# A change to a kernel

A Trainium2 kernel in raw Bass. Each change is traced through the code before it is run; then its result is given, and at the end why.

## The inputs

From the reference program:

~~~python
kernel_name = 'mk_seq_postln_d1_jaxref_r4_790da4'
~~~

The reference program's inputs, by name, type and shape:

~~~text
L0_attn_x: float32 [2, 2048, 256]
L0_attn_norm_w: float32 [256]
L0_attn_norm_b: float32 [256]
L0_attn_in_proj_w: float32 [1024, 256]
L0_attn_conv_w: float32 [512, 1, 4]
L0_attn_conv_b: float32 [512]
L0_attn_x_proj_w: float32 [33, 512]
L0_attn_dt_w: float32 [512, 1]
L0_attn_dt_b: float32 [512]
L0_attn_A_log: float32 [512, 16]
L0_attn_D_skip: float32 [512]
L0_attn_out_proj_w: float32 [256, 512]
L0_ffn_router_w: float32 [256, 8]
L0_ffn_router_b: float32 [8]
L0_ffn_w1: float32 [8, 256, 1024]
L0_ffn_b1: float32 [8, 1024]
L0_ffn_w2: float32 [8, 1024, 256]
L0_ffn_b2: float32 [8, 256]
~~~

## The kernel

This version passes the check below. Parts that the changes do not touch are left out, as marked.

~~~python
from contextlib import ExitStack
import concourse.bass as bass
from concourse import mybir
F32 = mybir.dt.float32
BF16 = mybir.dt.bfloat16
U32 = mybir.dt.uint32
ALU = mybir.AluOpType
ACT = mybir.ActivationFunctionType
P = 128
DIM = 256
DI = 512
DG = DI // P
KD = DIM // P
NST = 16
TAPS = 4
BATCH, SEQ = 2, 2048
TOK = BATCH * SEQ
NT = TOK // P
SEC = 512
QT = SEC // P
NB = NST // QT
STEPS = NB * DG
TPB = SEQ // P
XR = 12
EXPERTS, HID, CAP = 8, 1024, 640
SLOTS = EXPERTS * CAP
ST = CAP // P
HG = HID // P
HALF = CAP // 2
ROW = DIM + 2
EPS = 1e-5
FAR = 1.0e6
LEAD = QT + 2
BACK = LEAD + QT
RT = 10
LAG = 5
FT = 4
SCAN0 = STEPS
U0 = 2 * STEPS
# ... lines 40 to 45 left out
def past(n):
    return n + 1
def build(nc, x, norm_w, norm_b, in_w, conv_w, conv_b, xp_w, dt_w, dt_b, a_log, d_skip, out_w,
          router_w, router_b, w1, b1, w2, b2, out):
    with ExitStack() as ctx:
        scope = [ctx]
        def sb(name, shape, dt=F32):
            return scope[0].enter_context(nc.sbuf_tensor(name, shape, dt))
        def sem(name):
            return ctx.enter_context(nc.semaphore(name))
        b_rows = nc.dram_tensor("b_rows", [NT // QT, NST, SEC], F32, kind="Internal").ap()
        slot_rows = nc.dram_tensor("slot_rows", [SLOTS, ROW], F32, kind="Internal").ap()
        y_rows = nc.dram_tensor("y_rows", [TOK, DIM], F32, kind="Internal").ap()
        banks = ctx.enter_context(nc.psum_tensor("banks", [P, 8, 512], F32))
        hT_ps = [banks[:, 2, :], banks[:, 3, :]]
        front_a, front_b = banks[:, 4, :], banks[:, 5, :]
# ... lines 62 to 104 left out
        sz = sb("sz", [P, RT, DG, P])
# ... lines 106 to 112 left out
        b_bc = sb("b_bc", [P, 2, NB, SEC])
# ... lines 114 to 182 left out
        z_psum = sem("z_psum")
        halo_in = sem("halo_in")
        xi_done = sem("xi_done")
        conv_psum = sem("conv_psum")
        sz_done = sem("sz_done")
        xct_done = sem("xct_done")
        xc_done = sem("xc_done")
        xp_psum = sem("xp_psum")
        xp_done = sem("xp_done")
        b_stored = sem("b_stored")
        b_loaded = sem("b_loaded")
# ... lines 194 to 200 left out
        u_ready = sem("u_ready")
# ... lines 202 to 209 left out
        y_done = sem("y_done")
# ... lines 211 to 218 left out
        y_stored = sem("y_stored")
# ... lines 220 to 261 left out
        out_st = [sem("out_st_even"), sem("out_st_odd")]
        def apart(eng):
            eng.nop(nofuse=True)
        SPANS = {"A": (0, NT),
                 "B": (1, NT + 1),
                 "F": (2, NT + 2),
                 "L": (LEAD - 1, NT + LEAD - 1),
                 "C": (LEAD, NT + LEAD),
                 "E": (LEAD + 1, NT + LEAD + 1),
                 "D": (BACK, NT + BACK),
                 "R": (BACK + 1, NT + BACK + 1)}
        def phases(names):
            ends = sorted({n for s in names for n in SPANS[s]})
            return [(a, b, [s for s in names if SPANS[s][0] <= a and b <= SPANS[s][1]])
                    for a, b in zip(ends, ends[1:])]
        def tcol(t):
            return bass.ds((t % QT) * P, P)
        block = ctx.enter_context(nc.Block())
        @block.sync
        def _(sp):
            def load_expert(e, k):
                sp.dma_start(w1_sb[k][:, :, :], w1[e].rearrange("(k p) n -> p k n", p=P)).then_inc(w_in[k], 16)
                sp.dma_start(w2_sb[k][:, :, :], w2[e].rearrange("(g p) n -> p g n", p=P)).then_inc(w_in[k], 16)
# ... lines 285 to 301 left out
            for first, last, stages in phases("ABLDR"):
                with sp.Fori(first, last) as i:
                    t, b, c1, p, q = i, i - 1, i - LEAD + 1, i - BACK, i - BACK - 1
                    if "A" in stages:
# ... lines 306 to 308 left out
                        sp.dma_start(x_ring[:, (t + 1) % XR, :],
                                     x.rearrange("(t p) d -> t p d", p=P)[(t + 1) % NT, :, :])\
                            .then_inc(x_loaded, 16)
                    if "R" in stages:
                        sp.wait_ge(x1_done, past(q + 1))
                        sp.dma_start(y_rows.rearrange("(t p) d -> t p d", p=P)[q, :, :],
                                     x1_tile[:, :]).then_inc(y_stored, 16)
                    if "B" in stages:
                        sp.wait_ge(xp_done, past(3 * (b + 1)))
                        sp.dma_start(b_rows[b // QT, :, tcol(b)], bt_tile[1:1 + NST, :]).then_inc(b_stored, 16)
                    if "L" in stages:
                        sp.wait_ge(b_stored, 16 * QT * (c1 // QT + 1) + 16)
                        apart(sp)
                        sp.wait_ge(u_ready, STEPS * c1 + U0 - STEPS)
                        sp.dma_start(b_bc[:, c1 % 2, :, :].rearrange("p n t -> p (n t)"),
                                     b_rows.rearrange("s n t -> (s n t)").rearrange("(c r) -> c r", r=NB * SEC)[c1, :]
                                     .partition_broadcast(P)).then_inc(b_loaded, 16)
            sp.wait_ge(scattered, 32 * NT + 16)
            sp.wait_ge(y_stored, 16 * NT + 16)
            for k in range(2):
                sp.dma_start(xg[:, k], slot_rows.rearrange("(e t p) c -> e p t c", p=P, t=ST)[k])\
# ... lines 330 to 345 left out
            for s in range(NT // FT):
                sp.wait_ge(fo_done, FT * (s + 1))
                sp.dma_start(out_v[s], yo[:, s % 2]).then_inc(out_st[s % 2], 16)
                if s + 2 < NT // FT:
                    sp.dma_start(yt[:, s % 2], y_v[s + 2]).then_inc(yt_in[s % 2], 16)
            sp.wait_ge(out_st[0], 16 * (NT // FT // 2))
            sp.wait_ge(out_st[1], 16 * (NT // FT // 2))
        @block.gpsimd
        def _(pool):
# ... lines 355 to 383 left out
            def make_u(c, k):
                j, g = k // DG, k % DG
                if k == 0:
                    pool.wait_ge(dx_done, past(QT * (c // QT) + QT))
                    pool.wait_ge(b_loaded, 16 * (c + 1))
                pool.wait_ge(scans_done, STEPS * c + k - 3 + SCAN0)
                apart(pool)
                pool.tensor_tensor(u[:, k % 4, :], dx[:, (c // QT) % 2, g, :], b_bc[:, c % 2, j, :],
                                   ALU.mult).then_inc(u_ready, 1)
            def make_delta(f, c, scanning):
                pool.wait_ge(sprelu_done, past(f + 1))
                pool.wait_ge(spln_done, f + 1)
                if scanning:
                    pool.wait_ge(scans_done, STEPS * QT * (c // QT) + SCAN0)
                apart(pool)
                pool.tensor_tensor(delta[:, (f // QT) % 2, :, tcol(f)], sp_ln[:, :, :], sp_relu[:, :, :],
                                   ALU.add).then_inc(delta_done, 1)
            def make_dx(f):
                pool.wait_ge(delta_done, past(f + 1))
                pool.wait_ge(xc_done, past(f + 1))
                apart(pool)
                pool.tensor_tensor(dx[:, (f // QT) % 2, :, tcol(f)], delta[:, (f // QT) % 2, :, tcol(f)],
                                   xc[:, f % RT, :, :], ALU.mult).then_inc(dx_done, 1)
            def number_rows(q):
                pool.wait_ge(scattered, 32 * q + 16)
                apart(pool)
                pool.tensor_copy(rows[:, :, DIM + 1], token_no[:, bass.ds(q, 1)].to_broadcast([P, 2]))\
                    .then_inc(ids_done, 1)
            def dispatch(q, k):
                if k == 0:
                    pool.wait_ge(slot_done, q + 1)
                    pool.wait_ge(gate_done, past(q + 1))
                    pool.wait_ge(x1_copied, past(q + 1))
                    pool.wait_ge(ids_done, q + 1)
                apart(pool)
                pool.indirect_dma_start(
                    slot_rows[:, :], bass.IndirectOffsetOnAxis(ap=slot[:, k:k + 1], axis=0),
                    rows[:, k, :], None, bounds_check=SLOTS - 1, oob_is_err=False).then_inc(scattered, 16)
            for first, last, stages in phases("FCR"):
                with pool.Fori(first, last) as i:
                    f, c, q = i - 2, i - LEAD, i - BACK - 1
                    for k in range(STEPS):
                        if "C" in stages:
                            make_u(c, k)
                        if "F" in stages and k == 2:
                            make_delta(f, c, "C" in stages)
                        if "F" in stages and k == 5:
                            make_dx(f)
                        if "R" in stages and k == 8:
                            number_rows(q)
                        if "R" in stages and k in (14, 15):
                            dispatch(q, k - 14)
            pool.wait_ge(scattered, 32 * NT + 16)
            pool.wait_ge(y_stored, 16 * NT + 16)
            pool.dma_start(b2_bc[:, :, :].rearrange("p e d -> p (e d)"),
                           b2.rearrange("e d -> (e d)").partition_broadcast(P)).then_inc(added, 16)
            def add_rows(e, k):
                pool.wait_ge(added, 16 * ST * e + 16)
                pool.sem_inc(landed, 1)
                apart(pool)
                pool.wait_ge(gidx_done, e + 1)
                for t in range(ST):
                    pool.wait_ge(eow_done, past(ST * e + t + 1))
                    apart(pool)
                    pool.indirect_dma_start(
                        y_rows[:, :], bass.IndirectOffsetOnAxis(ap=gidx[:, k, t:t + 1], axis=0), eo_w[:, k, t, :],
                        None, bounds_check=TOK - 1, oob_is_err=False, compute_op=ALU.add).then_inc(added, 16)
# ... lines 451 to 462 left out
        def _(act):
            for count, credit in ((scans_done, SCAN0), (u_ready, U0), (hT_psum, HT0), (acc_done, ACC0),
                                  (carry_saved, CARRY0), (acc_zeroed, ACCZ0), (gelu_done, GEL0), (eob_done, EOB0),
                                  (b_stored, 16), (y_stored, 16)):
                act.sem_inc(count, credit)
            for count in (xc_done, y_done, sz_done, yT_psum, z_psum, conv_psum, xi_done, dx_done, dt_psum, delta_done,
                          gate_done, down_psum, xp_done, pos_done, lg_done, sprelu_done, xgT_done, xnT_psum, o_psum,
                          x1_done, x1_copied, gexp_done, cnt_psum, taken_done, eow_done, landed, r_done, x1T_done,
# ... lines 471 to 479 left out
            def decay(c, k):
                j, g = k // DG, k % DG
                if k == 0:
                    act.wait_ge(delta_done, past(QT * (c // QT) + QT))
                act.wait_ge(scans_done, STEPS * c + k - 3 + SCAN0)
                act.activation(decays[k % 4], delta[:, (c // QT) % 2, g, :], ACT.Exp,
                               scale=nega[:, bass.ds((c % QT) * NB + j, 1), g]).then_inc(decay_ready, 1)
            def clear_acc(p):
                act.wait_ge(acct_done, p + 1)
                act.activation(acc[:, (p // QT) % 2, p % QT, :], zero[:, 0:1].to_broadcast([P, DI]), ACT.Copy)\
                    .then_inc(acc_zeroed, 1)
            def front_inverse_std(t):
                act.wait_ge(mv1_done, t + 1)
                apart(act)
                act.activation(veps[:, 0:1], mv[:, 0, 1:2], ACT.Ln, bias=eps[:, 0:1]).then_inc(veps1_done, 1)
                act.wait_ge(veps1_done, t + 1)
                act.activation(rstd[:, 0:1], veps[:, 0:1], ACT.Exp, scale=-0.5).then_inc(rstd1_done, 1)
            def back_inverse_std(p):
                act.wait_ge(mv2_done, p + 1)
                apart(act)
                act.activation(veps2[:, :], mv2[:, 1:2], ACT.Ln, bias=eps[:, 0:1]).then_inc(veps2_done, 1)
                act.wait_ge(veps2_done, p + 1)
                act.activation(rstd2[:, :], veps2[:, :], ACT.Exp, scale=-0.5).then_inc(rstd2_done, 1)
            def take_xnT(t):
                act.wait_ge(xnT_psum, past(t + 1))
                act.wait_ge(z_psum, past(t))
                for k in range(KD):
                    act.activation(xnT[:, k, :], front_a[:, k * P:(k + 1) * P], ACT.Identity,
                                   bias=nb_sb[:, k:k + 1], scale=nw_sb[:, k:k + 1]).then_inc(xnT_done, 1)
            def take_xi(t):
                act.wait_ge(xi_psum, t + 1)
                act.wait_ge(conv_psum, past(t))
                act.wait_ge(xi_done, past(2 * t))
                act.activation(xi[:, :, 0:TAPS - 1], halo[:, t // TPB, :, :], ACT.Copy).then_inc(halo_in, 1)
                ps = front_b.rearrange("p (g t) -> p g t", g=DG)
                act.activation(xi[:, :, TAPS - 1:], ps, ACT.Copy).then_inc(xi_done, 1)
                act.wait_ge(halo_in, t + 1)
                apart(act)
                act.activation(halo[:, t // TPB, :, :], ps[:, :, P - TAPS + 1:P], ACT.Copy).then_inc(xi_done, 1)
            def take_z_xc(t, back, p):
                act.wait_ge(z_psum, past(t + 1))
                if back:
                    act.wait_ge(y_done, past(p + 1))
                act.activation(sz[:, t % RT, :, :], front_a.rearrange("p (g t) -> p g t", g=DG),
                               ACT.Silu).then_inc(sz_done, 1)
                act.wait_ge(conv_psum, past(t + 1))
                act.wait_ge(xc_done, past(t))
                for g in range(DG):
                    act.activation(xc_tile[:, g, :], front_b[:, g * P:(g + 1) * P], ACT.Silu,
                                   bias=cb_sb[:, g:g + 1]).then_inc(xct_done, 1)
                act.preload_act_table_set("natural_log_exp_and_others")
            def keep_xc(b, back, q):
                act.wait_ge(xct_done, DG * (b + 1))
                if back:
                    act.wait_ge(yT_psum, past(q + 1))
                act.activation(xc[:, b % RT, :, :], xc_tile[:, :, :], ACT.Copy).then_inc(xc_done, 1)
            def take_xp(t):
                act.wait_ge(xp_psum, t + 1)
                act.wait_ge(b_stored, 16 * t + 16)
                act.activation(bt_tile[:, :], front_a[0:1 + NST, 0:P], ACT.Copy).then_inc(xp_done, 1)
                act.wait_ge(dt_psum, past(t))
                act.activation(xp0[0:1, :], front_a[0:1, 0:P], ACT.Copy).then_inc(xp_done, 1)
                act.activation(c_sb[:, (t // QT) % 3, t % QT, :], front_a[:, P:P + NST], ACT.Copy)\
                    .then_inc(xp_done, 1)
            def softplus_part(b, n):
                v = front_b.rearrange("p (g t) -> p g t", g=DG)
                if n == 0:
                    act.wait_ge(dt_psum, past(b + 1))
                    act.wait_ge(delta_done, past(b))
                    act.activation(sp_ln[:, :, :], v, ACT.Abs).then_inc(spabs_done, 1)
                if n == 1:
                    act.activation(sp_relu[:, :, :], v, ACT.Relu).then_inc(sprelu_done, 1)
                if n == 2:
                    act.wait_ge(spabs_done, b + 1)
                    act.activation(sp_ln[:, :, :], sp_ln[:, :, :], ACT.Exp, scale=-1.0).then_inc(spexp_done, 1)
                if n == 3:
                    act.wait_ge(spexp_done, b + 1)
                    act.activation(sp_ln[:, :, :], sp_ln[:, :, :], ACT.Ln, bias=1.0).then_inc(spln_done, 1)
            def fill_rows(q):
                act.wait_ge(x1_done, past(q + 1))
                act.wait_ge(scattered, 32 * q + 16)
                act.activation(rows[:, :, 0:DIM],
                               x1_tile[:, :].rearrange("p (a d) -> p a d", a=1).to_broadcast([P, 2, DIM]), ACT.Copy)\
                    .then_inc(x1_copied, 1)
            def take_x1T(q):
                act.wait_ge(x1T_psum, past(q + 1))
                act.activation(x1T[:, :, :].rearrange("p k t -> p (k t)"), back_a[:, 0:KD * P], ACT.Copy)\
                    .then_inc(x1T_done, 1)
            def gate_exps(p):
                act.wait_ge(negmax_done, p + 1)
                act.wait_ge(gate_done, past(p))
                act.activation(gexp[:, :], logits[:, :], ACT.Exp, bias=negmax[:, 0:1], accum_out=gden[:, 0:1])\
                    .then_inc(gexp_done, 1)
                act.activation(gtop[:, :], top8[:, 0:2], ACT.Exp, bias=negmax[:, 0:1]).then_inc(gexp_done, 1)
# ... lines 574 to 576 left out
            for first, last, stages in phases("ABCDR"):
                with act.Fori(first, last) as i:
                    t, c, p, q = i, i - LEAD, i - BACK, i - BACK - 1
                    for k in range(STEPS):
                        if "C" in stages:
                            decay(c, k)
                        if "B" in stages and k == 0:
                            keep_xc(t - 1, "R" in stages, q)
                        if "R" in stages and k == 3:
                            fill_rows(q)
                        if "R" in stages and k == 4:
                            take_x1T(q)
                        if "A" in stages and k == 6:
                            take_xnT(t)
                        if "R" in stages and k == 8:
                            gate_exps(q)
                        if "A" in stages and k == 9:
                            take_xi(t)
                        if "B" in stages and k == 10:
                            if "C" in stages:
                                act.wait_ge(acc_done, QT * NST * (c // QT) + ACC0)
                            take_xp(t - 1)
                        if "D" in stages and k == 11:
# ... lines 600 to 604 left out
                            softplus_part(t - 1, k - 11)
                        if "A" in stages and k == 14:
                            front_inverse_std(t + 1)
                        if "D" in stages and k == 15:
                            back_inverse_std(p)
                    if "A" in stages:
                        take_z_xc(t, "D" in stages, p)
            def gelu(e, k):
                act.wait_ge(down_psum, past(ST * e))
                for m in range(HG):
                    act.wait_ge(up_psum, HG * e + m + 1)
                    pair = banks[:, 2 * (m % 2):2 * (m % 2) + 2, 0:HALF]
                    act.activation(hid[:, m, :].rearrange("p (a b) -> p a b", a=2), pair, ACT.Gelu,
                                   bias=b1_sb[:, e, m:m + 1]).then_inc(gelu_done, 1)
            act.wait_ge(scattered, 32 * NT + 16)
            with act.Fori(0, EXPERTS // 2) as pair:
                e = 2 * pair
# ... lines 622 to 633 left out
        def _(pe):
            pe.wait_ge(masks_made, 8)
            def state_sums(c, k):
                j, tt = k // DG, k % DG
                if tt == 0:
                    pe.wait_ge(scans_done, STEPS * c + DG * (j + 1) + SCAN0)
                pe.wait_ge(acc_done, STEPS * c + k - 1 + ACC0)
                for g in range(DG):
                    mm = pe.transpose(hT_ps[k % 2][:, g * P:(g + 1) * P], h[:, j % 2, g, tt * P:(tt + 1) * P],
                                      ident[:, :])
                mm.then_inc(hT_psum, 1)
            def x_norm_T(t):
                pe.wait_ge(xn_done, t + 1)
                pe.wait_ge(sz_done, past(t))
                for k in range(KD):
                    mm = pe.transpose(front_a[:, k * P:(k + 1) * P], xn[:, k * P:(k + 1) * P], ident[:, :])
                mm.then_inc(xnT_psum, 1)
            def project_in(half, bank, m):
                for k in range(KD):
                    mm = pe.matmul(bank[:, m * P:(m + 1) * P],
                                   in_sb[:, k, half * DI + m * P:half * DI + (m + 1) * P], xnT[:, k, :],
                                   start=(k == 0), stop=(k == KD - 1))
                return mm
            def convolve(g):
                for j in range(TAPS):
                    mm = pe.matmul(front_b[:, g * P:(g + 1) * P], conv_diag[:, g, j, :], xi[:, g, j:j + P],
                                   start=(j == 0), stop=(j == TAPS - 1))
                return mm
            def project_x(b):
                pe.wait_ge(xnT_done, KD * (b + 1))
                pe.wait_ge(xct_done, DG * (b + 1))
                for g in range(DG):
                    pe.matmul(front_a[0:1 + NST, 0:P], xp_sb[:, g, 0:1 + NST], xc_tile[:, g, :],
                              start=(g == 0), stop=(g == DG - 1))
                for g in range(DG):
                    mm = pe.matmul(front_a[:, P:P + NST], xc_tile[:, g, :], xp_sb[:, g, 1 + NST:],
                                   start=(g == 0), stop=(g == DG - 1))
                mm.then_inc(xp_psum, 1)
            def project_dt(t):
                pe.wait_ge(xp_done, past(3 * (t + 1)))
                for g in range(DG):
                    mm = pe.matmul(front_b[:, g * P:(g + 1) * P], dt_sb[:, g * P:(g + 1) * P], xp0[:, :],
                                   start=True, stop=True)
                mm.then_inc(dt_psum, 1)
            def y_channels(p):
                pe.wait_ge(acct_done, p + 1)
                pe.wait_ge(x1T_done, past(p))
                for g in range(DG):
                    pe.matmul(back_a[:, g * P:(g + 1) * P], acc_tile[:, g * P:(g + 1) * P], ident[:, :],
                              start=True, stop=False)
                    mm = pe.matmul(back_a[:, g * P:(g + 1) * P], skip_diag[:, g, :],
                                   xc[:, p % RT, g, :], start=False, stop=True)
                mm.then_inc(yT_psum, 1)
            def project_out(p, g0, g1):
                for g in range(g0, g1):
                    mm = pe.matmul(back_b[:, 0:DIM], y_tile[:, g, :], out_sb[:, g, :],
                                   start=(g == 0), stop=(g == DG - 1))
                return mm
            def x1_T(p):
                pe.wait_ge(x1_done, past(p + 1))
                for k in range(KD):
                    mm = pe.transpose(back_a[:, k * P:(k + 1) * P], x1_tile[:, k * P:(k + 1) * P], ident[:, :])
                mm.then_inc(x1T_psum, 1)
            def route(p):
                pe.wait_ge(x1T_done, past(p + 1))
                pe.wait_ge(r_done, past(p + 1))
                for k in range(KD):
                    mm = pe.matmul(back_b[:, 0:EXPERTS], x1T[:, k, :], rw_sb[:, k, :],
                                   start=(k == 0), stop=(k == KD - 1))
                mm.then_inc(lg_psum, 1)
            def count(p):
                pe.wait_ge(mask_done, p + 1)
                pe.matmul(back_b[:, 0:EXPERTS], upper_b[:, :], mask_b[:, :], start=True, stop=True)
                pe.matmul(back_b[:, EXPERTS:2 * EXPERTS], ones_b[:, :], mask_b[:, :], start=True, stop=True)\
                    .then_inc(cnt_psum, 1)
            for first, last, stages in phases("ABCDR"):
                with pe.Fori(first, last) as i:
                    t, b, c, p, q = i, i - 1, i - LEAD, i - BACK, i - BACK - 1
                    for k in range(STEPS):
                        if "C" in stages:
                            state_sums(c, k)
                        if "A" in stages and k == 0:
                            x_norm_T(t)
                        if "A" in stages and k == 1:
                            pe.wait_ge(xnT_done, KD * (t + 1))
                            if "B" in stages:
                                pe.wait_ge(xct_done, DG * t)
# ... lines 721 to 726 left out
                            project_in(0, front_b, 3).then_inc(xi_psum, 1)
                        if "D" in stages and k == 3:
                            y_channels(p)
                        if "R" in stages and k == 4:
                            count(q)
                        if "B" in stages and k == 4:
                            if "A" in stages:
# ... lines 734 to 736 left out
                            if "A" in stages:
                                pe.wait_ge(xi_done, past(2 * (t + 1)))
                            project_dt(b)
                        if "D" in stages and k == 6:
                            pe.wait_ge(y_done, past(p + 1))
                            pe.wait_ge(pos_done, past(2 * p))
                            project_out(p, 0, 2)
                        if "D" in stages and k == 7:
                            project_out(p, 2, DG).then_inc(o_psum, 1)
                        if "A" in stages and k == 8:
                            pe.wait_ge(xi_done, past(2 * (t + 1)))
# ... lines 748 to 756 left out
                        if "A" in stages and k == 9:
                            convolve(2)
                            convolve(3).then_inc(conv_psum, 1)
                        if "A" in stages and k == 10:
                            if "B" in stages:
# ... lines 762 to 764 left out
                        if "A" in stages and k == 11:
                            project_in(1, front_a, 2)
                            project_in(1, front_a, 3).then_inc(z_psum, 1)
                        if "D" in stages and k == 13:
                            x1_T(p)
                        if "D" in stages and k == 15:
                            route(p)
            def gathered_T(e, k, kd):
                if kd == 0:
                    pe.wait_ge(xg_in[k], 8 * (e - k) + 16)
                pe.wait_ge(xgT_done, past(KD * e + kd))
                for t in range(ST):
                    mm = pe.transpose(banks[:, 6:8, :].rearrange("p a b -> p (a b)")[:, t * P:(t + 1) * P],
                                      xg[:, k, t, kd * P:(kd + 1) * P], ident[:, :])
                mm.then_inc(xgT_psum, 1)
            def expert(e, k, following):
# ... lines 781 to 793 left out
                for t in range(ST):
# ... lines 795 to 798 left out
                    mm.then_inc(down_psum, 1)
            pe.wait_ge(scattered, 32 * NT + 16)
            gathered_T(0, 0, 0)
            gathered_T(0, 0, 1)
# ... lines 803 to 809 left out
        def _(dve):
            def scan_step(c, k):
                j, g = k // DG, k % DG
                if g == 0:
                    dve.wait_ge(hT_psum, DG * (NB * c + j) - 4 + HT0)
                    dve.wait_ge(carry_saved, NB * c + j - 1 + CARRY0)
                dve.wait_ge(u_ready, STEPS * c + k + 1 + U0)
                dve.wait_ge(decay_ready, STEPS * c + k + 1)
                dve.tensor_tensor_scan(h[:, j % 2, g, :], decays[k % 4], u[:, k % 4, :],
                                       carry[:, c // TPB, bass.ds((c % QT) * NB + j, 1), g],
                                       ALU.mult, ALU.add).then_inc(scans_done, 1)
            def save_carry(c, j):
                dve.wait_ge(scans_done, STEPS * c + DG * (j + 1) + SCAN0)
                apart(dve)
                dve.tensor_copy(carry[:, c // TPB, bass.ds((c % QT) * NB + j, 1), :]
                                .rearrange("p a g -> p (a g)"), h[:, j % 2, :, SEC - 1])\
                    .then_inc(carry_saved, 1)
            def add_state(c, k):
                j, tt = k // DG, k % DG
                n = STEPS * c + k
                if k == 0:
                    dve.wait_ge(acc_zeroed, QT * (c // QT) - QT + ACCZ0)
                    dve.wait_ge(xp_done, past(3 * QT * (c // QT) + 3 * QT))
                dve.wait_ge(hT_psum, n + 1 + HT0)
                dve.wait_ge(acc_done, n - 3 + ACC0)
                a = acc[:, (c // QT) % 2, tt, :]
                dve.scalar_tensor_tensor(out=a, in0=hT_ps[tt % 2],
                                         scalar=c_sb[:, (c // QT) % 3, tt, bass.ds((c % QT) * NB + j, 1)],
                                         in1=a, op0=ALU.mult, op1=ALU.add).then_inc(acc_done, 1)
            def take_acc(p):
                dve.wait_ge(acc_done, QT * NST * (p // QT) + QT * NST + ACC0)
                dve.wait_ge(yT_psum, past(p))
                apart(dve)
                dve.tensor_copy(acc_tile[:, :], acc[:, (p // QT) % 2, p % QT, :]).then_inc(acct_done, 1)
            def front_stats(t):
                dve.wait_ge(x_loaded, 16 * (t + 1))
                dve.bn_stats(stat[:, 0, :], x_ring[:, t % XR, :]).then_inc(st1_done, 1)
            def front_mean(t):
                dve.wait_ge(st1_done, t + 1)
                apart(dve)
                dve.bn_aggr(mv[:, 0, :], stat[:, 0, :]).then_inc(mv1_done, 1)
            def front_norm(t):
                dve.wait_ge(rstd1_done, t + 1)
                dve.wait_ge(xnT_psum, past(t))
                dve.tensor_scalar(xn[:, :], x_ring[:, t % XR, :], mv[:, 0, 0:1], rstd[:, 0:1],
                                  ALU.subtract, ALU.mult).then_inc(xn_done, 1)
            def gate_y(p):
                dve.wait_ge(yT_psum, past(p + 1))
                dve.wait_ge(o_psum, past(p))
                dve.tensor_tensor(y_tile[:, :, :], back_a.rearrange("p (g t) -> p g t", g=DG),
                                  sz[:, p % RT, :, :], ALU.mult).then_inc(y_done, 1)
            def residual(p):
                dve.wait_ge(o_psum, past(p + 1))
                dve.wait_ge(x1_done, past(p))
                dve.scalar_tensor_tensor(out=r_tile[:, :], in0=x_ring[:, p % XR, :], scalar=2.0,
                                         in1=back_b[:, 0:DIM], op0=ALU.mult, op1=ALU.add)\
                    .then_inc(r_done, 1)
            def residual_stats(p):
                dve.wait_ge(r_done, past(p + 1))
                dve.bn_stats(stat2[:, :], r_tile[:, :]).then_inc(st2_done, 1)
            def residual_mean(p):
                dve.wait_ge(st2_done, p + 1)
                apart(dve)
                dve.bn_aggr(mv2[:, :], stat2[:, :]).then_inc(mv2_done, 1)
            def norm_x1(p):
                dve.wait_ge(rstd2_done, p + 1)
                dve.wait_ge(y_stored, 16 * p + 16)
                dve.wait_ge(x1_copied, past(p))
                dve.wait_ge(x1T_psum, past(p))
                dve.tensor_scalar(x1_tile[:, :], r_tile[:, :], mv2[:, 0:1], rstd2[:, 0:1],
                                  ALU.subtract, ALU.mult).then_inc(x1_done, 1)
            def choose(q, part):
                if part == 0:
                    dve.wait_ge(lg_psum, q + 1)
                    dve.wait_ge(gexp_done, past(2 * q))
                    dve.tensor_tensor(logits[:, :], back_b[:, 0:EXPERTS], rb_sb[:, :], ALU.add)\
                        .then_inc(lg_done, 1)
                if part == 1:
                    dve.wait_ge(lg_done, past(q + 1))
                    apart(dve)
                    dve.max(top8[:, :], logits[:, :]).then_inc(top_done, 1)
                if part == 2:
                    dve.wait_ge(top_done, q + 1)
                    apart(dve)
                    dve.max_index(idx8[:, :], top8[:, :], logits[:, :]).then_inc(idx_done, 1)
                    dve.tensor_scalar(negmax[:, :], top8[:, 0:1], -1.0, None, ALU.mult).then_inc(negmax_done, 1)
                if part == 3:
                    dve.wait_ge(idx_done, q + 1)
                    dve.tensor_copy(idxf[:, :], idx8[:, 0:2]).then_inc(idxf_done, 1)
                if part == 4:
                    dve.wait_ge(idxf_done, q + 1)
                    for k in range(2):
                        dve.tensor_scalar(choice[:, k, :], iota8[:, :], idxf[:, k:k + 1], None, ALU.is_equal)\
                            .then_inc(choice_done, 1)
                if part == 5:
                    dve.wait_ge(choice_done, 2 * (q + 1))
                    dve.wait_ge(cnt_psum, past(q))
                    dve.tensor_tensor(mask_b[:, :], choice[:, 0, :], choice[:, 1, :], ALU.add)\
                        .then_inc(mask_done, 1)
            def gate_weights(q, part):
                if part == 0:
                    dve.wait_ge(gexp_done, past(2 * q + 2))
                    dve.reciprocal(grec[:, :], gden[:, :]).then_inc(grec_done, 1)
                if part == 1:
                    dve.wait_ge(grec_done, q + 1)
                    dve.wait_ge(scattered, 32 * q + 16)
                    dve.tensor_scalar(rows[:, :, DIM], gtop[:, :], grec[:, 0:1], None, ALU.mult)\
                        .then_inc(gate_done, 1)
            def place(q, part):
                if part == 0:
                    dve.wait_ge(cnt_psum, past(q + 1))
                    dve.wait_ge(taken_done, past(q))
                    dve.tensor_tensor(pos[:, :], back_b[:, 0:EXPERTS], taken[:, :], ALU.add)\
                        .then_inc(pos_done, 1)
                if part == 1:
                    dve.wait_ge(pos_done, past(2 * q + 1))
                    dve.tensor_tensor(taken[:, :], back_b[:, EXPERTS:2 * EXPERTS], taken[:, :], ALU.add)\
                        .then_inc(pos_done, 1)
                if part == 2:
                    dve.wait_ge(pos_done, past(2 * q + 2))
                    dve.tensor_tensor(pick[:, :, :], choice[:, :, :],
                                      pos[:, :].rearrange("p (a e) -> p a e", a=1).to_broadcast([P, 2, EXPERTS]),
                                      ALU.mult).then_inc(taken_done, 1)
                if part == 3:
                    dve.wait_ge(taken_done, past(q + 1))
                    dve.tensor_reduce(posk[:, :], pick[:, :, :], mybir.AxisListType.X, ALU.add)\
                        .then_inc(pick_done, 1)
                if part == 4:
                    dve.wait_ge(pick_done, q + 1)
                    dve.scalar_tensor_tensor(out=slotf[:, :], in0=idxf[:, :], scalar=float(CAP), in1=posk[:, :],
                                             op0=ALU.mult, op1=ALU.add).then_inc(slotf_done, 1)
                    dve.tensor_scalar(over[:, :], posk[:, :], float(CAP), FAR, ALU.is_ge, ALU.mult)\
                        .then_inc(over_done, 1)
                if part == 5:
                    dve.wait_ge(slotf_done, q + 1)
                    dve.wait_ge(over_done, q + 1)
                    dve.wait_ge(scattered, 32 * q + 16)
                    dve.tensor_tensor(slot[:, :], slotf[:, :], over[:, :], ALU.add).then_inc(slot_done, 1)
# ... lines 948 to 963 left out
            for first, last, stages in phases("ACEDR"):
                with dve.Fori(first, last) as i:
                    t, c, p, q = i, i - LEAD, i - BACK, i - BACK - 1
                    for k in range(STEPS):
                        if "C" in stages:
                            scan_step(c, k)
                        if "R" in stages and k == 0:
                            norm_x1(q)
                        if "A" in stages and k == 1:
                            front_norm(t)
                        if "R" in stages and k in (5, 6, 7):
                            choose(q, 2 * (k - 5))
                        if "D" in stages and k == 5:
                            take_acc(p)
                        if "D" in stages and k == 9:
                            gate_y(p)
                        if "R" in stages and k in (10, 11, 12):
                            place(q, 2 * k - 19)
                        if "R" in stages and k == 13:
                            gate_weights(q, 1)
                        if "A" in stages and k == 11:
                            front_stats(t + 1)
                        if "D" in stages and k == 13:
                            residual_stats(p)
                        if "E" in stages and k < LAG:
                            add_state(c - 1, k + STEPS - LAG)
                        if "C" in stages and k >= LAG:
                            add_state(c, k - LAG)
                        if "E" in stages and k == 0:
                            save_carry(c - 1, NB - 1)
                        if "C" in stages and k >= DG and k % DG == 0:
                            save_carry(c, k // DG - 1)
                        if "R" in stages and k in (5, 6, 7):
                            choose(q, 2 * (k - 5) + 1)
                        if "R" in stages and k in (9, 10, 11):
                            place(q, 2 * (k - 9))
                        if "R" in stages and k == 12:
                            gate_weights(q, 0)
                        if "A" in stages and k == 11:
                            front_mean(t + 1)
                        if "D" in stages and k == 12:
                            residual(p)
                        if "D" in stages and k == 13:
                            residual_mean(p)
            def take_gathered(e, k):
                dve.wait_ge(xg_in[k], 8 * (e - k) + 16)
                dve.wait_ge(landed, past(e))
                dve.tensor_copy(gidx[:, k, :], xg[:, k, :, ROW - 1]).then_inc(gidx_done, 1)
                for kd in range(KD):
                    dve.wait_ge(xgT_psum, KD * e + kd + 1)
                    dve.tensor_copy(xgT[:, k, kd, :],
                                    banks[:, 6:8, :].rearrange("p a b -> p (a b)")[:, 0:CAP])\
                        .then_inc(xgT_done, 1)
            def weigh(e, k, following):
                if following:
                    take_gathered(e + 1, 1 - k)
                dve.wait_ge(landed, past(e))
                dve.wait_ge(eow_done, past(ST * e))
                for t in range(ST):
                    dve.wait_ge(down_psum, past(ST * e + t + 1))
                    dve.tensor_tensor(eo[:, t, :], banks[:, 4 + (ST * k + t) % 2, 0:DIM], b2_bc[:, e, :],
                                      ALU.add).then_inc(eob_done, 1)
                    dve.wait_ge(eob_done, ST * e + t + 1 + EOB0)
                    dve.tensor_scalar(eo_w[:, k, t, :], eo[:, t, :], xg[:, k, t, DIM:DIM + 1], None, ALU.mult)\
                        .then_inc(eow_done, 1)
# ... lines 1029 to 1052 left out
_INS = ["x", "norm_w", "norm_b", "in_proj_w", "conv_w", "conv_b", "x_proj_w", "dt_w", "dt_b", "A_log", "D_skip",
        "out_proj_w", "router_w", "router_b", "w1", "b1", "w2", "b2"]
def kernel(**inputs):
# ... lines 1056 to 1061 left out
    for name in _INS:
# ... lines 1063 to 1076 left out
        args.append(nc.dram_tensor(f"in_{name}_dram", a.shape, _mybir.dt.from_np(a.dtype), kind="ExternalInput").ap())
    out = nc.dram_tensor("out_0_dram", (TOK, DIM), F32, kind="ExternalOutput").ap()
# ... lines 1079 to 1082 left out
~~~

## The check

Each version is built for the chip and then run in the instruction-level simulator with its race detector on. The run must end, and the outputs must be finite and agree with the reference within bounds. A version can fail by a data race, a semaphore race, a deadlock, NaN or inf, wrong values, a read of memory that it has not written, or a refusal by the build. The simulator fills memory that was never written with NaN and refuses most reads of bytes that still belong to an earlier tile.

## Change 1, to the kernel above

~~~diff
--- before.py
+++ after.py
@@ -269,7 +269,8 @@
                  "C": (LEAD, NT + LEAD),
                  "E": (LEAD + 1, NT + LEAD + 1),
                  "D": (BACK, NT + BACK),
-                 "R": (BACK + 1, NT + BACK + 1)}
+                 "R": (BACK + 1, NT + BACK + 1),
+                 "S": (BACK + 2, NT + BACK + 2)}
         def phases(names):
             ends = sorted({n for s in names for n in SPANS[s]})
             return [(a, b, [s for s in names if SPANS[s][0] <= a and b <= SPANS[s][1]])
@@ -309,6 +310,13 @@
                         sp.dma_start(x_ring[:, (t + 1) % XR, :],
                                      x.rearrange("(t p) d -> t p d", p=P)[(t + 1) % NT, :, :])\
                             .then_inc(x_loaded, 16)
+                    if "L" in stages:
+                        sp.wait_ge(b_stored, 16 * QT * (c1 // QT + 1) + 16)
+                        apart(sp)
+                        sp.wait_ge(u_ready, STEPS * c1 + U0 - STEPS)
+                        sp.dma_start(b_bc[:, c1 % 2, :, :].rearrange("p n t -> p (n t)"),
+                                     b_rows.rearrange("s n t -> (s n t)").rearrange("(c r) -> c r", r=NB * SEC)[c1, :]
+                                     .partition_broadcast(P)).then_inc(b_loaded, 16)
                     if "R" in stages:
                         sp.wait_ge(x1_done, past(q + 1))
                         sp.dma_start(y_rows.rearrange("(t p) d -> t p d", p=P)[q, :, :],
@@ -316,13 +324,6 @@
                     if "B" in stages:
                         sp.wait_ge(xp_done, past(3 * (b + 1)))
                         sp.dma_start(b_rows[b // QT, :, tcol(b)], bt_tile[1:1 + NST, :]).then_inc(b_stored, 16)
-                    if "L" in stages:
-                        sp.wait_ge(b_stored, 16 * QT * (c1 // QT + 1) + 16)
-                        apart(sp)
-                        sp.wait_ge(u_ready, STEPS * c1 + U0 - STEPS)
-                        sp.dma_start(b_bc[:, c1 % 2, :, :].rearrange("p n t -> p (n t)"),
-                                     b_rows.rearrange("s n t -> (s n t)").rearrange("(c r) -> c r", r=NB * SEC)[c1, :]
-                                     .partition_broadcast(P)).then_inc(b_loaded, 16)
             sp.wait_ge(scattered, 32 * NT + 16)
             sp.wait_ge(y_stored, 16 * NT + 16)
             for k in range(2):
@@ -419,20 +420,20 @@
                 pool.indirect_dma_start(
                     slot_rows[:, :], bass.IndirectOffsetOnAxis(ap=slot[:, k:k + 1], axis=0),
                     rows[:, k, :], None, bounds_check=SLOTS - 1, oob_is_err=False).then_inc(scattered, 16)
-            for first, last, stages in phases("FCR"):
+            for first, last, stages in phases("FCRS"):
                 with pool.Fori(first, last) as i:
                     f, c, q = i - 2, i - LEAD, i - BACK - 1
                     for k in range(STEPS):
                         if "C" in stages:
                             make_u(c, k)
-                        if "F" in stages and k == 2:
+                        if "S" in stages and k in (0, 1):
+                            dispatch(q - 1, k)
+                        if "F" in stages and k == 3:
                             make_delta(f, c, "C" in stages)
-                        if "F" in stages and k == 5:
+                        if "F" in stages and k == 6:
                             make_dx(f)
                         if "R" in stages and k == 8:
                             number_rows(q)
-                        if "R" in stages and k in (14, 15):
-                            dispatch(q, k - 14)
             pool.wait_ge(scattered, 32 * NT + 16)
             pool.wait_ge(y_stored, 16 * NT + 16)
             pool.dma_start(b2_bc[:, :, :].rearrange("p e d -> p (e d)"),
@@ -516,14 +517,14 @@
                 act.wait_ge(halo_in, t + 1)
                 apart(act)
                 act.activation(halo[:, t // TPB, :, :], ps[:, :, P - TAPS + 1:P], ACT.Copy).then_inc(xi_done, 1)
-            def take_z_xc(t, back, p):
-                act.wait_ge(z_psum, past(t + 1))
+            def take_z_xc(b, back, q):
+                act.wait_ge(z_psum, past(b + 1))
                 if back:
-                    act.wait_ge(y_done, past(p + 1))
-                act.activation(sz[:, t % RT, :, :], front_a.rearrange("p (g t) -> p g t", g=DG),
+                    act.wait_ge(y_done, past(q + 1))
+                act.activation(sz[:, b % RT, :, :], front_a.rearrange("p (g t) -> p g t", g=DG),
                                ACT.Silu).then_inc(sz_done, 1)
-                act.wait_ge(conv_psum, past(t + 1))
-                act.wait_ge(xc_done, past(t))
+                act.wait_ge(conv_psum, past(b + 1))
+                act.wait_ge(xc_done, past(b))
                 for g in range(DG):
                     act.activation(xc_tile[:, g, :], front_b[:, g * P:(g + 1) * P], ACT.Silu,
                                    bias=cb_sb[:, g:g + 1]).then_inc(xct_done, 1)
@@ -580,15 +581,19 @@
                     for k in range(STEPS):
                         if "C" in stages:
                             decay(c, k)
-                        if "B" in stages and k == 0:
+                        if "R" in stages and k == 2:
+                            back_inverse_std(q)
+                        if "B" in stages and k == 3:
+                            take_z_xc(t - 1, "R" in stages, q)
+                        if "B" in stages and k == 4:
                             keep_xc(t - 1, "R" in stages, q)
-                        if "R" in stages and k == 3:
-                            fill_rows(q)
                         if "R" in stages and k == 4:
                             take_x1T(q)
+                        if "R" in stages and k == 5:
+                            fill_rows(q)
                         if "A" in stages and k == 6:
                             take_xnT(t)
-                        if "R" in stages and k == 8:
+                        if "R" in stages and k == 9:
                             gate_exps(q)
                         if "A" in stages and k == 9:
                             take_xi(t)
@@ -605,10 +610,6 @@
                             softplus_part(t - 1, k - 11)
                         if "A" in stages and k == 14:
                             front_inverse_std(t + 1)
-                        if "D" in stages and k == 15:
-                            back_inverse_std(p)
-                    if "A" in stages:
-                        take_z_xc(t, "D" in stages, p)
             def gelu(e, k):
                 act.wait_ge(down_psum, past(ST * e))
                 for m in range(HG):
@@ -714,6 +715,8 @@
                             state_sums(c, k)
                         if "A" in stages and k == 0:
                             x_norm_T(t)
+                        if "R" in stages and k == 0:
+                            route(q)
                         if "A" in stages and k == 1:
                             pe.wait_ge(xnT_done, KD * (t + 1))
                             if "B" in stages:
@@ -727,7 +730,7 @@
                             project_in(0, front_b, 3).then_inc(xi_psum, 1)
                         if "D" in stages and k == 3:
                             y_channels(p)
-                        if "R" in stages and k == 4:
+                        if "R" in stages and k == 5:
                             count(q)
                         if "B" in stages and k == 4:
                             if "A" in stages:
@@ -737,11 +740,11 @@
                             if "A" in stages:
                                 pe.wait_ge(xi_done, past(2 * (t + 1)))
                             project_dt(b)
-                        if "D" in stages and k == 6:
+                        if "D" in stages and k == 7:
                             pe.wait_ge(y_done, past(p + 1))
                             pe.wait_ge(pos_done, past(2 * p))
                             project_out(p, 0, 2)
-                        if "D" in stages and k == 7:
+                        if "D" in stages and k == 8:
                             project_out(p, 2, DG).then_inc(o_psum, 1)
                         if "A" in stages and k == 8:
                             pe.wait_ge(xi_done, past(2 * (t + 1)))
@@ -767,8 +770,6 @@
                             project_in(1, front_a, 3).then_inc(z_psum, 1)
                         if "D" in stages and k == 13:
                             x1_T(p)
-                        if "D" in stages and k == 15:
-                            route(p)
             def gathered_T(e, k, kd):
                 if kd == 0:
                     pe.wait_ge(xg_in[k], 8 * (e - k) + 16)
@@ -967,23 +968,23 @@
                     for k in range(STEPS):
                         if "C" in stages:
                             scan_step(c, k)
-                        if "R" in stages and k == 0:
+                        if "R" in stages and k == 1:
                             norm_x1(q)
                         if "A" in stages and k == 1:
                             front_norm(t)
-                        if "R" in stages and k in (5, 6, 7):
-                            choose(q, 2 * (k - 5))
                         if "D" in stages and k == 5:
                             take_acc(p)
+                        if "R" in stages and k in (6, 7, 8):
+                            choose(q, 2 * (k - 6))
                         if "D" in stages and k == 9:
                             gate_y(p)
                         if "R" in stages and k in (10, 11, 12):
-                            place(q, 2 * k - 19)
-                        if "R" in stages and k == 13:
-                            gate_weights(q, 1)
+                            place(q, 2 * (k - 10))
                         if "A" in stages and k == 11:
                             front_stats(t + 1)
-                        if "D" in stages and k == 13:
+                        if "R" in stages and k == 13:
+                            gate_weights(q, 0)
+                        if "D" in stages and k == 14:
                             residual_stats(p)
                         if "E" in stages and k < LAG:
                             add_state(c - 1, k + STEPS - LAG)
@@ -993,17 +994,17 @@
                             save_carry(c - 1, NB - 1)
                         if "C" in stages and k >= DG and k % DG == 0:
                             save_carry(c, k // DG - 1)
-                        if "R" in stages and k in (5, 6, 7):
-                            choose(q, 2 * (k - 5) + 1)
-                        if "R" in stages and k in (9, 10, 11):
-                            place(q, 2 * (k - 9))
-                        if "R" in stages and k == 12:
-                            gate_weights(q, 0)
+                        if "R" in stages and k in (6, 7, 8):
+                            choose(q, 2 * (k - 6) + 1)
+                        if "R" in stages and k in (10, 11, 12):
+                            place(q, 2 * (k - 10) + 1)
                         if "A" in stages and k == 11:
                             front_mean(t + 1)
-                        if "D" in stages and k == 12:
+                        if "R" in stages and k == 13:
+                            gate_weights(q, 1)
+                        if "D" in stages and k == 13:
                             residual(p)
-                        if "D" in stages and k == 13:
+                        if "D" in stages and k == 14:
                             residual_mean(p)
             def take_gathered(e, k):
                 dve.wait_ge(xg_in[k], 8 * (e - k) + 16)
~~~

### Trace

1. Hunks in order.
- SPANS gains `"S": (BACK + 2, NT + BACK + 2)`, that is 12 to NT+12 with BACK = 10 and NT = 32.
- SP: the "L" block (`b_bc`, `b_loaded`) moves ahead of "R" and "B".
- Pool: `dispatch` moves from R k=14,15 to S k=0,1 with q-1; `make_delta` 2→3, `make_dx` 5→6.
- ACT: `take_z_xc` is renamed to (b, back, q). It moves from the end of trip t to k=3 of the next trip (`sz`, `xc_tile`, banks `front_a`, `front_b`). `back_inverse_std` goes from D k=15 to R k=2, `keep_xc` to 4, `fill_rows` to 5, `gate_exps` to 9.
- PE: `route` goes from D k=15 to R k=0, `count` 4→5, `project_out` 6,7→7,8.
- DVE: `norm_x1` 0→1, `choose` to 6..8, `place` to 10..12, `gate_weights` to 13, `residual` to 13, stats and mean to 14.

2. SP. At i=5, c1=0 and L needs `b_stored` 16·4·1+16 = 80, so blocks 0..3; block 3 is stored at i=4, before this trip. At i=9, c1=4 needs blocks 0..7, the last stored at i=8. Could L wait on its own trip's B? The need is at most b=i-2, so no. The other wait, `STEPS * c1 + U0 - STEPS`, asks for u of c1-2 = i-7, made by Pool in trip i-1; it also frees the `b_bc` half being rewritten. Blocks cannot mix their increments, since `take_xp` waits on `b_stored` for every earlier block before the next B source is written.

3. Pool. First S trip: i=12, q=1, so `dispatch(0, k)`; last: i=43, q-1=31, in a phase with S alone. All 64 scatters are issued before `scattered, 32 * NT + 16`. The operands `rows` and `slot` of q-1 are held longer now; does the next trip overwrite them? `fill_rows(q)`, `number_rows(q)`, `gate_weights(q, 1)` and `place(q, 5)` each wait `scattered` 32q+16, which with the 16 of Pool's first DMA on it, the fill of `slot_rows`, means all scatters through q-1. Dispatch's own waits name values made in the previous trip (`slot_done` at DVE k=12, `gate_done` at k=13, `x1_copied` at ACT k=5). `fill_rows` at ACT k=5 waits on Pool k=0,1, which does not need that ACT position.

4. `make_dx(f)` with f=i-2 needs `xc_done, past(f + 1)`; `keep_xc(i-2)` ran in trip i-1 at k=4. `make_delta` needs `spln_done` of f, from trip i-1's softplus. `make_u(c, 0)` needs dx through 4(c//4)+3; at c%4=0 that is c+3 = i-3, made in trip i-1. These close.

5. `take_z_xc(t - 1, "R" in stages, q)`. b=i-1 and q=i-11 differ by 10=RT, so `sz[b % RT]` is slot q%10; the line `act.wait_ge(y_done, past(q + 1))` covers its reader `gate_y(q)`, in trip i-1. At i=1..10 without R, b=0..9 touch fresh slots. Last: b=31 at i=32, where R is present. Banks: z stays in `front_a` into the next trip, and `x_norm_T(t)` waits `sz_done, past(t)`, t copies plus credit. Convolution stays in `front_b`, and `project_in(0, front_b, …)` is behind `xct_done, DG * t`. `xc_tile` is safe: `xc_done, past(b)` covers `keep_xc(b-1)`, and `conv_psum` of b comes after `project_x(b-1)` on PE, whose matmuls complete in program order per the Trainium skill's TensorE page.

6. `keep_xc` at k=4 follows on ACT and waits `xct_done, DG * (b + 1)`, so the read-after-write has its semaphore; slot b%10 is released by `yT_psum, past(q + 1)`. The Silu is followed by the same preload of the ln/exp set.

7. Deadlock, trip boundary. PE's `x1_T(p)` at k=13 of trip i-1 waits on `norm_x1`, now DVE k=1 of trip i. That needs ACT k=2, `back_inverse_std(q)`, whose `mv2_done` comes from DVE k=14 of i-1. Do these need PE beyond 13? DVE k=0 needs `hT_psum` 16c-4, state 11 of c-1, already issued; `add_state(c-1, 11)` likewise. ACT k=0..2 has only decays first. So PE proceeds; its states 14 and 15 need adds 12 and 13, at DVE k=1 and k=2, after `norm_x1`. No cycle.

8. Trip i onward. PE k=0: scan 3 (DVE k=3), `sz_done` (ACT k=3), `x1T_done` for `route(q)` (ACT k=4). Those ACT points need z and conv of trip i-1 and `x1_T` of trip i-1. DVE k=4 needs state 15 of c-1, met. DVE k=6 `choose(q, 0)` needs route, PE k=0. ACT k=6 needs x_norm_T, PE k=0. PE k=3 needs add 1 (DVE k=6) and `take_acc` (DVE k=5). DVE k=8 needs state 3; its mask feeds `count` at PE k=5. DVE k=9 `gate_y` needs PE k=3. ACT k=9 `gate_exps` needs `negmax` from DVE k=7.

9. DVE k=10 `place(q, 0)` needs `count`, PE k=5, which needs add 3 (DVE k=8). PE k=7 needs `y_done` (DVE k=9), `pos_done, past(2 * p)` (place part 1, DVE k=10) and add 5 (DVE k=10). DVE k=12 needs state 7, issued ahead of project_out. PE k=8 needs scan 11; project_out stands ahead of the convolution. DVE k=13's residual stands after scan 13 and needs PE k=8. `project_dt`'s exact k and some waits of lines 734 to 736 and 748 to 756 are left out; for k=5, 6 or 7 it needs ACT k=10, which needs `xp_psum` (PE k=4) and scan 6. No cycle in the printed lines.

10. Bank `back_b`: route waits `r_done, past(q + 1)`, so the residual read is over; count is behind `mask_done`, after logits were read; project_out is behind both place reads. Bank `back_a`: y_channels waits `x1T_done, past(p)`; `x1_T` waits x1 of p, after gate_y. These order each PE write against the other engine's read, as the skill's PSUM page demands by bank.

11. DVE part order. choose: 0,1 at k=6; 2,3 at 7; 4,5 at 8. place: 0,1; 2,3; 4,5 at 10 to 12. Each part waits its producer's semaphore (`pos_done, past(2 * q + 1)`, `pick_done`, `slotf_done`), so adjacency adds no stale read. `gate_weights` 0 then 1 goes through `grec_done`. Residual (late in k=13) precedes stats and mean at k=14, which wait `r_done` and `st2_done`.

12. `x_ring`: the load of i+1 reuses block i-11's slot, whose residual is still in trip i-1; the SP wait is in left-out lines 306 to 308, untouched.

13. The changes keep every count, index and release consistent. The riskiest new access is the delayed read of `front_a` and `front_b` across the trip boundary, closed by `sz_done, past(t)` and `xct_done, DG * t`. The forecast is a pass, with residual doubt over the left-out PE waits.

Verdict before the run: it passes the check (chance of passing: 87 in 100).

### Result

The version failed with a semaphore race.

~~~text
SemaphoreRace: SP (I-162) increments semaphore 128:b_loaded from 16 to 32 and is not ordered after Pool (I-7308)'s wait for it >= 16, which can be met by SP (I-162) (incremented it to 16) and also by this update: on hardware the wait may pass after either.
~~~

## Trying a fix

Pool's wait for 16 is `pool.wait_ge(b_loaded, 16 * (c + 1))` in `make_u(0, 0)`; the increment from 16 to 32 is SP's load with c1=1, at i=6. Its `u_ready` wait asks for 16+32-16=32, exactly the credit U0, so it orders nothing after Pool's wait or load 0's completion. The `b_stored` wait asks for 80, as at c1=0. Formerly block B came first: its `xp_done` wait needed `take_xp(5)` at ACT k=10, hence scans of c=0 and `make_u(0, 0)`; in later trips R's `x1_done` wait ordered too. Moving L ahead of both removed that. The repair must put load c1 behind `make_u(c1 - 1, 0)`. Adding one to the `u_ready` wait does so in every trip and keeps the new position.

~~~diff
--- before.py
+++ after.py
@@ -314,5 +314,5 @@
                         sp.wait_ge(b_stored, 16 * QT * (c1 // QT + 1) + 16)
                         apart(sp)
-                        sp.wait_ge(u_ready, STEPS * c1 + U0 - STEPS)
+                        sp.wait_ge(u_ready, STEPS * c1 + U0 - STEPS + 1)
                         sp.dma_start(b_bc[:, c1 % 2, :, :].rearrange("p n t -> p (n t)"),
                                      b_rows.rearrange("s n t -> (s n t)").rearrange("(c r) -> c r", r=NB * SEC)[c1, :]
~~~

At c1=1 the wait becomes 33, the first product of c=0, issued after Pool's `b_loaded` wait; DVE's scan already waits for this value. At c1=0 it is 17, met by the credit of 32. `make_u(c1 - 1, 0)` needs load c1-1 and work of earlier trips, not this trip's R or B, so no cycle appears. The remaining risk is a second fault in the many moved stages, or in left-out waits. Chance of passing: 83 in 100.

The patched version passed the check.

The pass confirms that the one added count orders each load behind Pool's wait on the load before; no chip run was made. It cures the fault: the next load is issued only after the first product of the chunk before, so two loads are not in flight together. That overlap is given up, and SP's R and B blocks of that trip queue behind the wait. Restoring the old block order would also mend it, undoing that hunk. The repair did not have to stand behind `make_u(c1 - 1, 0)`: a wait by SP for `b_loaded` at 16 * c1 before load c1 would order its increments after those that Pool's wait counted.

## Why change 1 failed

When a wait counts a DMA's increments, an increment that it did not count is safe only when ordered after that wait or after the increments it counted. Before the change, B's and later R's wait on SP's queue supplied the first. A run on the chip can go wrong: the Trainium skill's DMA page says that, with two DMAs in flight on one semaphore, the later one's increments can pass the earlier one's wait before its data has landed.

The trace in hindsight. Step 2 missed the fault. It worked out correctly that `STEPS * c1 + U0 - STEPS` asks for u of c1-2 and that this frees the `b_bc` half. It then asked about mixed increments for `b_stored` only. It did not test `b_loaded`, the semaphore that the moved block increments, nor list which waits the block had stood behind.

A release two chunks back was taken as enough, though Pool's wait on the previous load belongs to c1-1, one chunk later. The patched version moves the same wait on by one product, into that chunk.

Step 13's claim that every count stays consistent is false for this reason, and it named the wrong access as the riskiest. The recounted values in step 2 (80, block i-2, i-7) are right.

To carry over. When a DMA that increments a shared semaphore is moved ahead of other waits on its queue, check that some remaining wait still orders each new issue after the consumer's wait on the previous load, or after that load's full completion. A buffer-release wait two chunks back does not do this.
